# A change to a kernel

A Trainium2 kernel in raw Bass. Each change is traced through the code before it is run; then its result is given, and at the end why.

## The inputs

The reference program's inputs, by name, type and shape:

~~~text
L0_attn_x: float32 [4, 1024, 128]
L0_attn_w_kv_down: float32 [128, 128]
L0_attn_w_kv_up: float32 [128, 2048]
L0_attn_w_q: float32 [128, 1024]
L0_attn_w_out: float32 [1024, 128]
L0_ffn_w_gate: float32 [352, 128]
L0_ffn_w_up: float32 [352, 128]
L0_ffn_w_down: float32 [128, 352]
L1_attn_wq: float32 [128, 128]
L1_attn_bq: float32 [128]
L1_attn_wk: float32 [128, 128]
L1_attn_bk: float32 [128]
L1_attn_wv: float32 [128, 128]
L1_attn_bv: float32 [128]
L1_attn_wo: float32 [128, 128]
L1_attn_bo: float32 [128]
L1_attn_rel_bias: float32 [32, 16]
L1_ffn_W1: float32 [512, 128]
L1_ffn_b1: float32 [512]
L1_ffn_W2: float32 [128, 512]
L1_ffn_b2: float32 [128]
~~~

## The kernel

This version passes the check below. Parts that the changes do not touch are left out, as marked.

~~~python
from contextlib import ExitStack
import concourse.bass as bass
from concourse import mybir
F32 = mybir.dt.float32
F32R = mybir.dt.float32r
BF16 = mybir.dt.bfloat16
I32 = mybir.dt.int32
ALU = mybir.AluOpType
ACT = mybir.ActivationFunctionType
AX = mybir.AxisListType
ds = bass.ds
P = 128
RING = 3
SLOT = 1024
BANK = 512
FP4_BLOCK = 16
NEG = -1e30
def two_layers(nc, x, w_kv_down, w_kv_up, w_q, w_out, w_gate, w_up, w_down,
               wq1, bq1, wk1, bk1, wv1, bv1, wo1, bo1, rel_bias, W1, b1, W2, b2, onehot, out):
    B, T, C = x.shape
    TILES = B * T // P
    TPB = T // P
    HD = w_q.shape[1]
    PAIRS = HD // P
    HS = 64
    I = w_gate.shape[0]
    IC = [(0, P), (P, P), (2 * P, I - 2 * P)]
    EPS = 1e-5
    with ExitStack() as ctx:
        def sb(name, shape, dt=F32, pool=ctx):
            return pool.enter_context(nc.sbuf_tensor(name, shape, dt))
        def psum(name, shape, dt=F32):
            return ctx.enter_context(nc.psum_tensor(name, shape, dt))
        def sem(name):
            return ctx.enter_context(nc.semaphore(name))
# ... lines 36 to 39 left out
        x_tok = sb("x_tok", [P, TILES, C])
# ... lines 41 to 43 left out
        HEADS = rel_bias.shape[1]
        HD1 = C // HEADS
        QUADS = HEADS // 4
        HALF = P // 2
        PAIR_MM = 48
        SHIFT = PAIR_MM
        NZ = B * QUADS
        F = W1.shape[0]
        FC = F // P
        SPAN = 3 * P
        PARTS = 3
        BAND_W = HALF + 112
        x_from = lambda f: HALF * (1 - f)
        m_from = lambda f: 16 + HALF * (1 - f)
        q_hi, q_lo, k_hi, k_lo = (nc.dram_tensor(n, (B, C, T), F32).ap() for n in ("q_hi", "q_lo", "k_hi", "k_lo"))
# ... lines 59 to 68 stand in the diff
            s0 = lambda name, shape, dt=F32: sb(name, shape, dt, L0)
            latT = s0("latT", [P, TILES * P])
            xqT = s0("xqT", [C, TILES * P])
# ... lines 72 to 78 left out
            A = ExitStack()
            with A:
                sa = lambda name, shape, dt=F32: sb(name, shape, dt, A)
                xn_tok = sa("xn_tok", [P, TILES, C])
                xq_tok = sa("xq_tok", [P, T])
                tmp_u = sa("tmp_u", [P, T])
                tmp_e = sa("tmp_e", [P, T])
                tmp_s = sa("tmp_s", [P, T])
                stat = sa("stat", [P, 6, TILES])
                blk = sa("blk", [P, 4, T // FP4_BLOCK])
                wkd = sa("wkd", [C, P])
                wgu_raw = sa("wgu_raw", [P, 6, C])
                wd_raw = sa("wd_raw", [P, I])
                w4_raw = sa("w4_raw", [P, 4, C])
                W1_raw = sa("W1_raw", [P, F])
                W2_raw = sa("W2_raw", [P, F])
# ... lines 95 to 105 stand in the diff
                offs = sa("offs", [HEADS, 2, 2, SPAN])
                rest = sa("rest", [HEADS, 2, SPAN])
                flip = sa("flip", [P, 2, P])
                x_part = sa("x_part", [HEADS, 2, PARTS, SPAN], BF16)
                m_part = sa("m_part", [HEADS, 2, SPAN], BF16)
                dcol = sa("dcol", [HEADS, 4])
                dcol_r = sa("dcol_r", [HEADS, 2], F32R)
                steps_sb = sa("steps_sb", [HEADS, 2, 2 * T], F32R)
                x_in = [sem(f"x_in{b}") for b in range(B)]
# ... lines 115 to 124 left out
                grp_free = sem("grp_free")
                w1_in = sem("w1_in")
                bias_in = sem("bias_in")
# ... lines 128 to 150 stand in the diff
                    return [xq_tok, tmp_u, tmp_e, tmp_s][b][:, :].rearrange("p (t c) -> p t c", c=C)
                assert B == 4
                LN_FIRST = 3 * B + 2 * B
                def fp4(dve, src, dst, nblk, done):
                    n = nblk * FP4_BLOCK
                    v = lambda a: a.rearrange("p (k j) -> p k j", j=FP4_BLOCK)
                    wide = lambda a: a.unsqueeze(2).broadcast_to([P, nblk, FP4_BLOCK])
                    amax, scale, rs, inv = (blk[:, r, 0:nblk] for r in range(4))
                    fp4_steps(dve, v(src), v(dst), v(tmp_u[:, 0:n]), tmp_e[:, 0:n], tmp_u[:, 0:n], tmp_s[:, 0:n],
                              v(tmp_s[:, 0:n]), amax, scale, rs, inv, wide, q_step, lambda k: done + k)
                    return done + FP4_OPS
                @blockA.sync
                def _(sp):
                    for b in range(B):
                        sp.dma_start(x_tok[:, b * TPB:(b + 1) * TPB, :], x_v[:, b * TPB:(b + 1) * TPB, :]).then_inc(x_in[b], 16)
# ... lines 166 to 168 left out
                    sp.dma_start(wo_all[:, :, :], w_out.rearrange("(g r) n -> r g n", r=P)).then_inc(w_in, 16)
                    for i, w in enumerate((wq1, wk1, wv1, wo1)):
                        sp.dma_start(w4_raw[:, i, :], w).then_inc(w1_in, 16)
# ... lines 172 to 178 stand in the diff
                        sp.dma_start(m_vals.ap()[diag].rearrange("a h n -> h a n"), m_part[:, diag, :]).then_inc(bias_out, 16)
                    sp.wait_ge(steps_set, 4)
                    for j in range(TPB):
# ... lines 182 to 187 stand in the diff
                def _(pool):
                    nc.gpsimd.memset(wgu_raw[:, :, :], 0.0).then_inc(wgu_clear, 1)
                    nc.gpsimd.memset(ident[:, :], 0.0).then_inc(pool_ready, 1)
# ... lines 191 to 194 left out
                    nc.gpsimd.affine_select(out=ident[:, :], in_=ident[:, :], compare_op=ALU.not_equal, fill=1.0,
                                            base=0, pattern=[[-1, P]], channel_multiplier=1).then_inc(pool_ready, 1)
                    for a in range(2):
                        own = slice(a * HS, (a + 1) * HS)
                        pool.wait_ge(fold_set, 2 + 2 * a)
                        nc.gpsimd.affine_select(out=fold[own, :, :], in_=fold[own, :, :], compare_op=ALU.not_equal, fill=1.0,
                                                base=0, pattern=[[HS, 2], [-1, P]], channel_multiplier=1).then_inc(fold_set, 1)
                        nc.gpsimd.affine_select(out=causal[own, :, :], in_=causal[own, :, :], compare_op=ALU.is_ge, fill=NEG,
                                                base=0, pattern=[[HS, 2], [-1, P]], channel_multiplier=1).then_inc(fold_set, 1)
                    pool.wait_ge(fold_set, 6)
                    nc.gpsimd.memset(ones[:, :], 1.0).then_inc(flip_step, 1)
                    nc.gpsimd.memset(flip[:, :, :], 0.0).then_inc(flip_step, 1)
                    pool.wait_ge(flip_step, 2)
                    for a in range(2):
                        half = flip[a * HALF:(a + 1) * HALF, :, :]
                        nc.gpsimd.affine_select(out=half, in_=half, compare_op=ALU.not_equal, fill=1.0,
# ... lines 211 to 261 stand in the diff
                    def quantise(b):
# ... lines 263 to 275 stand in the diff
                            dve.wait_ge(d_step, 2)
# ... lines 277 to 282 stand in the diff
                    dve.wait_ge(gu_in, 96)
                    q = fp4(dve, wgu_raw[:, :, :].rearrange("p k c -> p (k c)"), wgu_raw[:, :, :].rearrange("p k c -> p (k c)"), 6 * C // FP4_BLOCK, q)
                    q = fp4(dve, wd_raw[:, :], wd_raw[:, :], I // FP4_BLOCK, q)
                @blockA.scalar
                def _(act):
# ... lines 288 to 290 left out
                    for i, w in enumerate((w_gate, w_up)):
# ... lines 292 to 296 left out
                    layer_norm_scalar(nc, act, xn_tok, sqbuf, stat, eps_col, (B, TPB, C), ln_step, sq_done, std_done)
                    act.wait_ge(w1_in, 96)
                    for i, (junk, w) in enumerate(((ta, W1_raw), (tb, W2_raw))):
# ... lines 300 to 309 stand in the diff
                            nc.scalar.activation(asum[:, :], bank[:, 0:2], ACT.Copy).then_inc(grp_free, 1)
                        elif kind == "w1":
                            nc.scalar.activation(W1T[:, :], bank, ACT.Copy).then_inc(grp_free, 1)
                        elif kind == "w2":
                            nc.scalar.activation(W2T[:, :, :], bank.rearrange("p (k c) -> p k c", c=C), ACT.Copy).then_inc(grp_free, 1)
                        elif kind == "down":
                            nc.scalar.activation(wdT[:, 0:2, :], bank[:, 0:2 * P].rearrange("p (k c) -> p k c", c=C), ACT.Copy)
                            nc.scalar.activation(wdT[0:IC[2][1], 2, :], bank[0:IC[2][1], 2 * P:3 * P], ACT.Copy).then_inc(grp_free, 1)
                        elif kind in ("gate", "up"):
                            o = 0 if kind == "gate" else I
                            nc.scalar.activation(wguT[:, o:o + I], bank[:, 0:I], ACT.Copy).then_inc(grp_free, 1)
                        else:
                            dst = {"xn": xnT, "lat": latT, "xq": xqT}[kind]
                            nc.scalar.activation(dst[:, at:at + BANK], bank, ACT.Copy).then_inc(grp_free, 1)
                @blockA.tensor
                def _(pe):
                    pe.wait_ge(pool_ready, 3)
                    for g, (kind, b, h) in enumerate(groups):
                        bank = banks[g % 8]
                        if g >= 8:
                            pe.wait_ge(grp_free, g - 7)
                        if kind == "bias":
                            pe.wait_ge(bias_in, 32)
                            last = nc.tensor.matmul(bank[0:HEADS, 0:SPAN], rb[:, :], oh[:, b, :], start=True, stop=True)
                        elif kind == "w4":
# ... lines 335 to 338 left out
                        elif kind == "abs":
                            pe.wait_ge(flip_step, 2)
# ... lines 341 to 347 stand in the diff
                            pe.wait_ge(ln_step, LN_FIRST + 2 * (b + 1))
                            for j in range(4):
                                last = nc.tensor.transpose(bank[:, j * P:(j + 1) * P], xn_tok[:, b * TPB + 4 * h + j, :], ident[:, :])
                        elif kind == "lat":
                            pe.wait_ge(grp_free, g - 1)
                            last = nc.tensor.matmul(bank, wkd[:, :], xnT[:, b * T + h * BANK:b * T + (h + 1) * BANK], start=True, stop=True)
                        elif kind == "xq":
# ... lines 355 to 358 left out
                        elif kind in ("gate", "up"):
                            pe.wait_ge(q_step, FP4_OPS * (B + 1))
                            for j, (o, n) in enumerate(IC):
                                last = nc.tensor.transpose(bank[:, o:o + n], wgu_raw[0:n, (0 if kind == "gate" else 3) + j, :], ident[0:n, 0:n])
                        else:
                            pe.wait_ge(q_step, FP4_OPS * (B + 2))
# ... lines 365 to 368 left out
            with Bx:
# ... lines 370 to 450 left out
                def ffn_ops(dve, it):
# ... lines 452 to 455 left out
                    amax, scale, rs, inv = (hblk[:, r, :] for r in range(4))
# ... lines 457 to 507 left out
                def _(pe):
# ... lines 509 to 530 left out
                    def body(b, g, it):
# ... lines 532 to 606 left out
                        def down():
# ... lines 608 to 712 left out
                def _(dve):
# ... lines 714 to 721 left out
                    def body(b, g, it):
# ... lines 723 to 773 left out
                        xt = x_tok[:, ds(it, 1), :].rearrange("p a c -> p (a c)")
# ... lines 775 to 779 left out
                        xt = x_tok[:, ds(b * TPB, TPB), :]
# ... lines 781 to 784 left out
        with L1:
# ... lines 786 to 790 left out
            with D:
                sd = lambda name, shape, dt=F32: sb(name, shape, dt, D)
                qs = [sd(f"qs{s}", [P, 2, T], F32R) for s in range(2)]
                ks = [sd(f"ks{s}", [P, 2, T], F32R) for s in range(2)]
# ... lines 795 to 802 left out
                bsum = sd("bsum", [P, 2, C])
# ... lines 804 to 806 left out
                h_sb = [se(f"h_sb{r}", [P, FC, BANK]) for r in range(2)]
# ... lines 808 to 817 left out
                for s in range(2, QUADS):
                    qs.append(sd(f"qs{s}", [P, 2, T], F32R))
                    ks.append(sd(f"ks{s}", [P, 2, T], F32R))
# ... lines 821 to 825 left out
                ln1 = sem("ln1_step")
                sq1 = sem("sq1_done")
                std1 = sem("std1_done")
# ... lines 829 to 834 stand in the diff
                up_free = sem("up_free")
                dn_full = sem("dn_full")
                dn_free = sem("dn_free")
# ... lines 838 to 845 left out
                qk_in = [sem(f"qk_in{s}") for s in range(QUADS)]
# ... lines 847 to 895 left out
                FT = B * T // BANK
# ... lines 897 to 904 left out
                def ln_at(name):
                    k = LN_ORDER.index(name)
                    return sum(LN_OPS[n[0]] for n in LN_ORDER[:k + 1])
                def ring_claim(eng, b, pos):
                    eng.wait_ge(free1[pos % RING], FREE1 + AHEAD + b * PER_ROW + pos // RING)
                    return slot[pos % RING]
                def ring_filled(eng, b, pos):
                    eng.wait_ge(full1[pos % RING], AHEAD + b * PER_ROW + pos // RING + 1)
                def ring_freed(eng, b, pos):
                    eng.wait_ge(free1[pos % RING], FREE1 + AHEAD + b * PER_ROW + pos // RING + 1)
# ... lines 915 to 938 left out
                    return band_at(x_from(f), (kt, kt + 1), c)
                blockD = D.enter_context(nc.Block())
# ... lines 941 to 951 stand in the diff
                            o = a * HALF + r * HD1
                            eng.dma_start(dst[o:o + HD1, :, :].bitcast(F32),
                                          t[ds(b, 1), g * 4 * HD1:(g + 1) * 4 * HD1, :].rearrange("b (h m d) t -> m d (b h) t", m=2, d=HD1)[a]).then_inc(qk_in[g], 16)
                @blockD.sync
                def _(sp):
                    load = lambda b, g: (load_rows(sp, qs[g], b, g, (q_hi, q_hi, q_lo, q_lo)), load_rows(sp, ks[g], b, g, (k_hi, k_lo, k_hi, k_lo)))
                    def shift(s, use):
                        sp.wait_ge(misc_free, use + 1)
                        for a in range(2):
                            o = a * HALF + SHIFT
                            sp.dma_start(qs[s][o:o + 1, :, :].bitcast(F32).rearrange("a h (i t) -> a (h i) t", t=P),
                                         nmT[2 * TPB * a:2 * TPB * (a + 1), :].bitcast(F32)).then_inc(shift_in, 16)
                    with nc.allow_non_contiguous_dma(reason="a bias to one value a partition, once"):
                        sp.dma_start(bqk[:, 0:1], bq1.unsqueeze(1)).then_inc(cb_in, 16)
                        sp.dma_start(bqk[:, 1:2], bk1.unsqueeze(1)).then_inc(cb_in, 16)
                        sp.dma_start(b1_col[:, :], b1.rearrange("(k p) -> p k", p=P)).then_inc(cb_in, 16)
                    sp.dma_start(bv_row[:, :], bv1.unsqueeze(0).broadcast_to([P, C])).then_inc(cb_in, 16)
# ... lines 969 to 974 stand in the diff
                            for f in range(2):
                                for diag, x0, x1 in ((0, m_from(f), P), (1, P, m_from(f) + BAND_W)):
                                    sp.dma_start(bandT[own, f, :, x0 - m_from(f):x1 - m_from(f)],
                                                 bass.AP(m_vals, (2 * diag + a) * HEADS // 2 * SPAN + f * HALF + x0,
                                                         [[1, HALF], [SPAN, HEADS // 2], [1, x1 - x0]])).then_inc(band_in, 16)
                                for diag, x0, x1 in ((1, x_from(f), P), (0, P, x_from(f) + BAND_W)):
                                    sp.dma_start(band[own, f, :, :, x0 - x_from(f):x1 - x_from(f)].rearrange("r h k x -> r (h k) x"),
                                                 bass.AP(x_vals, (2 * diag + a) * HEADS // 2 * PARTS * SPAN + f * HALF + x0,
                                                         [[1, HALF], [SPAN, HEADS // 2 * PARTS], [1, x1 - x0]])).then_inc(band_in, 16)
                    def save(b):
                        for m, (hi, lo) in enumerate(((q_hi, q_lo), (k_hi, k_lo))):
# ... lines 986 to 1000 stand in the diff
                    for g in range(2, QUADS):
                        fixed_rows(sp, g)
                        load(0, g)
                    shift(0, 0)
                    def one(z, b, g, r, at, first, last):
                        nxt = None if first else ahead(b, g, QUADS - 1)
                        if nxt is not None:
                            ring_filled(sp, r, at["x", 0])
                            load(*nxt)
                        if not last:
                            shift((g + 1) % QUADS, nm_use(z + 1))
                        if g == 0 and not first:
                            ring_freed(sp, r, at["out"])
                            sp.dma_start(out[ds(b - 1, 1)].rearrange("b (t p) c -> p (b t) c", p=P), x_tok[:, ds((b - 1) * TPB, TPB), :]).then_inc(out_done, 16)
                        if last:
                            ring_freed(sp, r, at["out"])
                            sp.dma_start(out[B - 1:B].rearrange("b (t p) c -> p (b t) c", p=P), x_tok[:, b * TPB:(b + 1) * TPB, :]).then_inc(out_done, 16)
                    quads(sp, one)
                    sp.wait_ge(out_done, 16 * B)
                @blockD.gpsimd
                def _(pool):
# ... lines 1022 to 1025 left out
                    nc.gpsimd.tensor_tensor(bsum[:, 0, :], bsum[:, 0, :], bsum[:, 1, :], ALU.add).then_inc(bsum_set, 1)
                    pool.wait_ge(bsum_set, 1)
                    for b in range(B):
                        for m in range(2):
# ... lines 1030 to 1038 stand in the diff
                    pool.wait_ge(v4_set, 2)
                    for s in range(2):
                        nc.gpsimd.memset(v4[s][:, :, :, HD1:HD1 + 1], 1.0).then_inc(v4_set, 1)
                    pool.wait_ge(v4_set, 4)
# ... lines 1043 to 1048 stand in the diff
                            pool.wait_ge(av_done, AV0 + AV * z + AV)
                            stage(*nxt)
                    quads(pool, one)
                @blockD.tensor
                def _(pe):
                    for s in range(2):
                        pe.nop().then_inc(full1[s], 1)
                    for _ in range(AV0):
                        pe.nop().then_inc(av_done, 1)
                    def turned(b):
                        pos = c_at["T", b]
                        pe.wait_ge(ln1, ln_at(f"C{b}"))
# ... lines 1061 to 1064 left out
                    def queries_or_keys(kind, b):
                        pos = c_at[kind, b]
                        ring_freed(pe, 0, c_at["T", b])
                        ps = ring_claim(pe, 0, pos)
                        for h in range(2):
                            last_ = nc.tensor.matmul(ps[:, h * BANK:(h + 1) * BANK], w4T[:, "QK".index(kind), :], xnT[:, b * T + h * BANK:b * T + (h + 1) * BANK],
# ... lines 1071 to 1075 left out
                        for t in range(TPB):
                            last_ = nc.tensor.matmul(ps[:, t * P:(t + 1) * P], xnT[:, b * T + t * P:b * T + (t + 1) * P], w4T[:, 2, :], start=True, stop=True)
                        last_.then_inc(full1[pos % RING], 1)
# ... lines 1079 to 1084 stand in the diff
                            pe.wait_ge(up_free, FC * t + FC)
                            if t:
                                pe.wait_ge(dn_free, t)
                        for f in range(FC):
                            last_ = nc.tensor.matmul(misc[:, j * P:(j + 1) * P], h_sb[t % 2][:, f, j * P:(j + 1) * P], W2T[:, f, :], start=(f == 0), stop=(f == FC - 1))
                        if j == 3:
                            last_.then_inc(dn_full, 1)
                    def m_score(b, pos, loads, g, u):
                        s = g
                        p, i, h = m_unit(u)
                        if u == 0:
                            pe.wait_ge(qk_in[g], 16 * (FIXED + LOADS * (loads + 1)))
                        ps = ring_claim(pe, b, pos)
                        folds = [(f, m_band(i, h, f)) for f in range(2) if m_band(i, h, f)]
                        for a in range(2):
                            own = slice(a * HALF, a * HALF + PAIR_MM)
                            last_ = nc.tensor.matmul(ps[:, a * BANK:(a + 1) * BANK], qs[s][own, p, i * P:(i + 1) * P], ks[s][own, p, h * BANK:(h + 1) * BANK],
# ... lines 1102 to 1108 left out
                    def nm_transpose(z):
                        pe.wait_ge(nm_ready, z + 1)
                        at = misc
                        if isinstance(z, int) and z == 0:
                            pe.wait_ge(up_free, FC * FT)
# ... lines 1114 to 1154 left out
                    def one(z, b, g, r, at, first, last):
# ... lines 1156 to 1218 left out
                def _(act):
                    def square(b):
                        act.wait_ge(ln1, ln_at(f"A{b}"))
                        if b == 3:
                            act.wait_ge(ln1, ln_at("B0"))
                        nc.scalar.activation(sq[b % 3][:, :, :], xn_tok[:, b * TPB:(b + 1) * TPB, :], ACT.Square).then_inc(sq1, 1)
                    def root(b):
                        own = slice(b * TPB, (b + 1) * TPB)
                        act.wait_ge(ln1, ln_at(f"B{b}"))
                        nc.scalar.activation(stat[:, 4, own], stat[:, 3, own], ACT.Sqrt, bias=eps_col[:, 0:1]).then_inc(std1, 1)
                    def copy_turned(b):
                        pos = c_at["T", b]
                        ring_filled(act, 0, pos)
                        nc.scalar.activation(xnT[:, b * T:(b + 1) * T], slot[pos % RING][:, :], ACT.Copy).then_inc(free1[pos % RING], 1)
                    def copy_qk(m, b):
                        pos = c_at["QK"[m], b]
                        ring_filled(act, 0, pos)
                        scale = HD1 ** -0.5 if m == 0 else 1.0
                        if b:
                            act.wait_ge(lo_done, 2 * (b - 1) + m + 1)
                        if b > 1:
                            act.wait_ge(qk_saved[b % 2][m], 32)
                        nc.scalar.activation(qk_f[m][:, :], slot[pos % RING][:, :], ACT.Identity, bias=bqk[:, m:m + 1], scale=scale).then_inc(qk_evac[m], 1)
# ... lines 1242 to 1244 left out
                        act.nop().then_inc(free1[pos % RING], 1)
                    def gelu(t, f):
# ... lines 1247 to 1249 left out
                        nc.scalar.activation(h_sb[t % 2][:, f, :], ymain[:, :], ACT.Gelu, bias=b1_col[:, f:f + 1]).then_inc(up_free, 1)
# ... lines 1251 to 1253 left out
                    nc.scalar.activation(bqk[:, 0:1], bqk[:, 0:1], ACT.Copy, scale=HD1 ** -0.5).then_inc(bq_scaled, 1)
# ... lines 1255 to 1264 left out
                    copy_qk(0, 1)
                    copy_qk(1, 1)
                    copy_turned(2)
# ... lines 1268 to 1273 stand in the diff
                    for t in range(FT):
                        for f in range(FC):
                            gelu(t, f)
                    act.nop().then_inc(y_copied, 1)
                    def one(z, b, g, r, at, first, last):
                        def copy_y(c):
# ... lines 1280 to 1282 left out
                            nc.scalar.activation(y_raw[c][:, :], ymain[:, :], ACT.Copy).then_inc(y_copied, 1)
                        def copy_yT():
                            ring_filled(act, r, at["yT"])
                            nc.scalar.activation(y_T[:, :], slot[at["yT"] % RING][:, :], ACT.Copy).then_inc(free1[at["yT"] % RING], 1)
# ... lines 1287 to 1302 left out
                def _(dve):
# ... lines 1304 to 1323 left out
                    def ln(name):
                        kind, b = name[0], int(name[1])
# ... lines 1326 to 1328 left out
                        if kind == "A":
                            nc.vector.tensor_reduce(stat[:, 0, own], x_tok[:, own, :], AX.X, ALU.add).then_inc(ln1, 1)
                            dve.wait_ge(ln1, n + 1)
                            nc.vector.tensor_scalar(stat[:, 1, own], stat[:, 0, own], 1.0 / C, None, ALU.mult).then_inc(ln1, 1)
                            dve.wait_ge(ln1, n + 2)
                            nc.vector.tensor_tensor(xn_tok[:, own, :], x_tok[:, own, :], wide(stat[:, 1, own]), ALU.subtract).then_inc(ln1, 1)
                        elif kind == "B":
                            dve.wait_ge(sq1, b + 1)
                            nc.vector.tensor_reduce(stat[:, 2, own], sq[b % 3][:, :, :], AX.X, ALU.add).then_inc(ln1, 1)
                            dve.wait_ge(ln1, n + 1)
                            nc.vector.tensor_scalar(stat[:, 3, own], stat[:, 2, own], 1.0 / C, None, ALU.mult).then_inc(ln1, 1)
                        else:
                            dve.wait_ge(std1, b + 1)
                            nc.vector.reciprocal(stat[:, 5, own], stat[:, 4, own]).then_inc(ln1, 1)
                            dve.wait_ge(ln1, n + 1)
                            nc.vector.tensor_tensor(xn_tok[:, own, :], xn_tok[:, own, :], wide(stat[:, 5, own]), ALU.mult).then_inc(ln1, 1)
                    def add_bias_v(b):
# ... lines 1346 to 1348 left out
                        ring_filled(dve, 0, pos)
                        nc.vector.tensor_tensor(v_all[:, b * TPB:(b + 1) * TPB, :], slot[pos % RING][:, :].rearrange("p (t c) -> p t c", c=C),
# ... lines 1351 to 1367 stand in the diff
                            add_down(k // FC - 1)
                        for u in m_in_cycle(k):
# ... lines 1370 to 1373 left out
                    add_down(FT - 1)
                    def one(z, b, g, r, at, first, last):
                        def normalise(z, g, c, use):
                            dve.wait_ge(misc_full, use + 1)
                            y_v = misc[:, :].rearrange("p (t j d) -> p t j d", j=4, d=32)
                            nc.vector.reciprocal(sum_inv[:, :].rearrange("p (t j) -> p t j", j=4), y_v[:, :, :, HD1]).then_inc(inv_step, 1)
                            dve.wait_ge(inv_step, 2 * z + c + 1)
                            nc.vector.tensor_tensor(y_tok[:, 4 * c:4 * c + 4, 32 * g:32 * g + 32].rearrange("p t (j d) -> p t j d", d=HD1), y_v[:, :, :, 0:HD1],
# ... lines 1382 to 1387 stand in the diff
                                .then_inc(free1[at["out"] % RING], 1)
                        for n in range(XT):
# ... lines 1390 to 1407 left out
def layer_norm_vector(nc, dve, x, xn, sqbuf, stat, dims, step, squared, rooted, arrived=None, after=None):
    B, TPB, C = dims
    rows = [slice(b * TPB, (b + 1) * TPB) for b in range(B)]
    wide = lambda a: a.unsqueeze(2).broadcast_to([P, TPB, C])
    n = 0
    for b, r in enumerate(rows):
        if arrived:
            dve.wait_ge(arrived[b], 16)
        nc.vector.tensor_reduce(stat[:, 0, r], x[:, r, :], AX.X, ALU.add).then_inc(step, 1)
        dve.wait_ge(step, n + 1)
        nc.vector.tensor_scalar(stat[:, 1, r], stat[:, 0, r], 1.0 / C, None, ALU.mult).then_inc(step, 1)
        dve.wait_ge(step, n + 2)
        nc.vector.tensor_tensor(xn[:, r, :], x[:, r, :], wide(stat[:, 1, r]), ALU.subtract).then_inc(step, 1)
        n += 3
    for b, r in enumerate(rows):
        dve.wait_ge(squared, b + 1)
        nc.vector.tensor_reduce(stat[:, 2, r], sqbuf(b), AX.X, ALU.add).then_inc(step, 1)
        dve.wait_ge(step, n + 1)
        nc.vector.tensor_scalar(stat[:, 3, r], stat[:, 2, r], 1.0 / C, None, ALU.mult).then_inc(step, 1)
        n += 2
    for b, r in enumerate(rows):
        dve.wait_ge(rooted, b + 1)
        nc.vector.reciprocal(stat[:, 5, r], stat[:, 4, r]).then_inc(step, 1)
        dve.wait_ge(step, n + 1)
        nc.vector.tensor_tensor(xn[:, r, :], xn[:, r, :], wide(stat[:, 5, r]), ALU.mult).then_inc(step, 1)
# ... lines 1433 to 1435 left out
def layer_norm_scalar(nc, act, xn, sqbuf, stat, eps_col, dims, step, squared, rooted):
    B, TPB, _ = dims
    rows = [slice(b * TPB, (b + 1) * TPB) for b in range(B)]
    for b, r in enumerate(rows):
        act.wait_ge(step, 3 * (b + 1))
        nc.scalar.activation(sqbuf(b), xn[:, r, :], ACT.Square).then_inc(squared, 1)
    for b, r in enumerate(rows):
        act.wait_ge(step, 3 * B + 2 * (b + 1))
        nc.scalar.activation(stat[:, 4, r], stat[:, 3, r], ACT.Sqrt, bias=eps_col[:, 0:1]).then_inc(rooted, 1)
FP4_OPS = 10
SHRINK = 1.0 + 2.0 ** -22
def fp4_steps(dve, src, dst, u3, e, u, t, t3, amax, scale, rs, inv, wide, step, at, into=None):
# ... lines 1448 to 1497 left out
~~~

## The check

Each version is built for the chip and then run in the instruction-level simulator with its race detector on. The run must end, and the outputs must be finite and agree with the reference within bounds. A version can fail by a data race, a semaphore race, a deadlock, NaN or inf, wrong values, a read of memory that it has not written, or a refusal by the build. The simulator fills memory that was never written with NaN and refuses most reads of bytes that still belong to an earlier tile.

## Change 1, to the kernel above

~~~diff
--- before.py
+++ after.py
@@ -59,10 +59,12 @@
         step_rows = nc.dram_tensor("step_rows", (HEADS, 16, T), F32).ap()
         x_vals = nc.dram_tensor("x_vals", (2, 2, HEADS // 2, PARTS, SPAN), BF16)
         m_vals = nc.dram_tensor("m_vals", (2, 2, HEADS // 2, SPAN), BF16)
+        hot_rows = nc.dram_tensor("hot_rows", (16, T), F32).ap()
+        one_row = nc.dram_tensor("one_row", (1, T), F32).ap()
         w4T = sb("w4T", [C, 4, P])
         W1T = sb("W1T", [C, F])
         W2T = sb("W2T", [P, FC, C])
-        rows = sb("rows", [P, 2 * T])
+        tinv = sb("tinv", [P, 2])
         flipb = sb("flipb", [P, 2, P], BF16)
         L0 = ExitStack()
         with L0:
@@ -95,11 +97,12 @@
                 absum = sa("absum", [P, 2])
                 asum = sa("asum", [P, 2])
                 tscale = sa("tscale", [P, 2])
-                tinv = sa("tinv", [P, 2])
+                ncol = sa("ncol", [HEADS, 2])
+                hot = sa("hot", [16, T])
+                one = sa("one", [1, T])
                 ones = sa("ones", [P, P])
                 ta = sa("ta", [P, F])
                 tb = sa("tb", [P, F])
-                tc_ = sa("tc", [P, F])
                 rb = sa("rb", [32, HEADS])
                 oh = sa("oh", [32, 2, SPAN])
                 vals = sa("vals", [HEADS, 2, SPAN])
@@ -128,23 +131,24 @@
                 flip_step = sem("flip_step")
                 rows_step = sem("rows_step")
                 wq_scaled = sem("wq_scaled")
-                off_step = sem("off_step")
+                off_act = sem("off_act")
+                rest_step = sem("rest_step")
+                hot_saved = sem("hot_saved")
                 bias_out = sem("bias_out")
                 abs_done = sem("abs_done")
                 t_scaled = sem("t_scaled")
-                t_step = sem("ternary_step")
                 d_step = sem("d_step")
                 steps_set = sem("steps_set")
                 steps_saved = sem("steps_saved")
                 x_v = x.rearrange("b (t p) c -> p (b t) c", p=P)
                 banks = [slot[0][:, 0:BANK], slot[0][:, BANK:], slot[1][:, 0:BANK], slot[1][:, BANK:],
                          tbank[0][:, :], tbank[1][:, :], ybank[0][:, :], ybank[1][:, :]]
-                groups = [("bias", 0, 0), ("bias", 1, 0), ("w4", 0, 0)]
+                groups = [("bias", 0, 0), ("bias", 1, 0), ("w4", 0, 0), ("w1", 0, 0), ("w2", 0, 0)]
                 for b in range(B):
                     groups += [("xn", b, 0), ("xn", b, 1), ("lat", b, 0), ("lat", b, 1), ("xq", b, 0), ("xq", b, 1)]
                     if b == 0:
                         groups += [("abs", 0, 0)]
-                groups += [("w1", 0, 0), ("w2", 0, 0), ("gate", 0, 0), ("up", 0, 0), ("down", 0, 0)]
+                groups += [("gate", 0, 0), ("up", 0, 0), ("down", 0, 0)]
                 group_at = {g: n for n, g in enumerate(groups)}
                 blockA = A.enter_context(nc.Block())
                 def sqbuf(b):
@@ -172,7 +176,10 @@
                     sp.dma_start(W1_raw[:, :].rearrange("p (k c) -> p k c", c=C), W1.rearrange("(k p) c -> p k c", p=P)).then_inc(w1_in, 16)
                     sp.dma_start(W2_raw[:, :], W2).then_inc(w1_in, 16)
                     sp.wait_ge(w_in, 64)
-                    sp.wait_ge(off_step, 8)
+                    sp.wait_ge(rows_step, 5)
+                    sp.dma_start(hot_rows, hot[:, :]).then_inc(hot_saved, 16)
+                    sp.dma_start(one_row, one[:, :]).then_inc(hot_saved, 16)
+                    sp.wait_ge(off_act, 8)
                     for diag in range(2):
                         sp.dma_start(x_vals.ap()[diag].rearrange("a h k n -> h a (k n)"),
                                      x_part[:, diag, :, :].rearrange("h k n -> h (k n)")).then_inc(bias_out, 16)
@@ -182,6 +189,7 @@
                         for r in range(2):
                             o = T - j * P
                             sp.dma_start(step_rows[:, TPB * r + j, :], steps_sb[:, r, o:o + T].bitcast(F32)).then_inc(steps_saved, 16)
+                    sp.wait_ge(hot_saved, 32)
                     sp.wait_ge(bias_out, 64)
                     sp.wait_ge(steps_saved, 16 * 2 * TPB)
                 @blockA.gpsimd
@@ -211,51 +219,21 @@
                                                 base=-(P - 1), pattern=[[HALF, 2], [1, P]], channel_multiplier=1).then_inc(flip_step, 1)
                     pool.wait_ge(flip_step, 4)
                     nc.gpsimd.tensor_copy(flipb[:, :, :], flip[:, :, :])
-                    nc.gpsimd.memset(rows[:, :], 0.0).then_inc(rows_step, 1)
-                    qrow = rows[:, 0:T].rearrange("p (i t) -> p i t", t=P)
-                    for n, o in enumerate((32, 40, HALF + 32, HALF + 40)):
-                        pool.wait_ge(rows_step, n + 1)
-                        nc.gpsimd.affine_select(out=qrow, in_=qrow, compare_op=ALU.not_equal, fill=1.0, base=-o,
+                    nc.gpsimd.memset(one[:, :], 1.0).then_inc(rows_step, 1)
+                    nc.gpsimd.memset(hot[:, :], 0.0).then_inc(rows_step, 1)
+                    hrow = hot[:, :].rearrange("p (i t) -> p i t", t=P)
+                    for n in range(2):
+                        pool.wait_ge(rows_step, 2 + n)
+                        nc.gpsimd.affine_select(out=hrow, in_=hrow, compare_op=ALU.not_equal, fill=1.0, base=-n * TPB,
                                                 pattern=[[-1, TPB], [0, P]], channel_multiplier=1).then_inc(rows_step, 1)
-                    for a in range(2):
-                        pool.wait_ge(rows_step, 5 + a)
-                        nc.gpsimd.affine_select(out=rows[:, T:2 * T], in_=rows[:, T:2 * T], compare_op=ALU.not_equal, fill=1.0, base=-(a * HALF + SHIFT),
-                                                pattern=[[0, T]], channel_multiplier=1).then_inc(rows_step, 1)
+                    pool.wait_ge(rows_step, 4)
+                    for r in range(2):
+                        nc.gpsimd.memset(steps_sb[:, r, 0:T].bitcast(F32), 0.0).then_inc(steps_set, 1)
+                    pool.nop().then_inc(rows_step, 1)
                     pool.wait_ge(w_in, 64)
                     nc.gpsimd.tensor_scalar(wq_all[:, :], wq_all[:, :], HS ** -0.5, None, ALU.mult).then_inc(wq_scaled, 1)
-                    pool.wait_ge(rows_step, 7)
                     pool.wait_ge(wq_scaled, 1)
-                    pool.wait_ge(grp_free, group_at["bias", 1, 0] + 1)
-                    for diag, at in ((0, SPAN - 2), (1, 0)):
-                        nc.gpsimd.tensor_scalar(offs[:, diag, :, :], vals[:, :, :], vals[:, 0, at:at + 1], None, ALU.subtract).then_inc(off_step, 1)
-                    pool.wait_ge(off_step, 2)
-                    nc.gpsimd.tensor_copy(m_part[:, :, :], offs[:, :, 1, :]).then_inc(off_step, 1)
-                    nc.gpsimd.tensor_copy(x_part[:, :, 0, :], offs[:, :, 0, :]).then_inc(off_step, 1)
-                    pool.wait_ge(off_step, 4)
-                    nc.gpsimd.tensor_tensor(rest[:, :, :], offs[:, :, 0, :], x_part[:, :, 0, :], ALU.subtract).then_inc(off_step, 1)
-                    pool.wait_ge(off_step, 5)
-                    nc.gpsimd.tensor_copy(x_part[:, :, 1, :], rest[:, :, :]).then_inc(off_step, 1)
-                    pool.wait_ge(off_step, 6)
-                    nc.gpsimd.tensor_tensor(rest[:, :, :], rest[:, :, :], x_part[:, :, 1, :], ALU.subtract).then_inc(off_step, 1)
-                    pool.wait_ge(off_step, 7)
-                    nc.gpsimd.tensor_copy(x_part[:, :, 2, :], rest[:, :, :]).then_inc(off_step, 1)
-                    pool.wait_ge(t_scaled, 2)
-                    for i, w in enumerate((W1_raw, W2_raw)):
-                        inv = tinv[:, i:i + 1]
-                        if i:
-                            pool.wait_ge(t_step, 5)
-                        nc.gpsimd.tensor_scalar(ta[:, :], w[:, :], inv, 0.5, ALU.mult, ALU.is_gt).then_inc(t_step, 1)
-                        nc.gpsimd.tensor_scalar(tb[:, :], w[:, :], inv, -0.5, ALU.mult, ALU.is_lt).then_inc(t_step, 1)
-                        pool.wait_ge(t_step, 5 * i + 2)
-                        nc.gpsimd.tensor_tensor(tc_[:, :], ta[:, :], tb[:, :], ALU.subtract).then_inc(t_step, 1)
-                        pool.wait_ge(t_step, 5 * i + 3)
-                        nc.gpsimd.tensor_tensor(ta[:, :], tc_[:, :], w[:, :], ALU.subtract).then_inc(t_step, 1)
-                        pool.wait_ge(t_step, 5 * i + 4)
-                        nc.gpsimd.tensor_tensor(w[:, :], ta[:, :], w[:, :], ALU.add).then_inc(t_step, 1)
-                    pool.wait_ge(d_step, 4)
-                    for r in range(2):
-                        nc.gpsimd.memset(steps_sb[:, r, 0:T].bitcast(F32), 0.0).then_inc(steps_set, 1)
-                        nc.gpsimd.tensor_scalar(steps_sb[:, r, T:2 * T], ones[0:HEADS, 0:1].broadcast_to([HEADS, T]), dcol[:, 2 + r:3 + r], None, ALU.mult).then_inc(steps_set, 1)
+                    pool.wait_ge(steps_set, 4)
                 @blockA.vector
                 def _(dve):
                     q = [0]
@@ -263,13 +241,9 @@
                         dve.wait_ge(ln_step, LN_FIRST + 2 * (b + 1))
                         if b:
                             dve.wait_ge(grp_full, group_at["xq", b - 1, 1] + 1)
-                        if b == 2:
-                            dve.wait_ge(grp_free, group_at["abs", 0, 0] + 1)
-                            nc.vector.tensor_scalar(tscale[:, :], asum[:, :], 1.0 / (F * C), 1e-8, ALU.mult, ALU.max).then_inc(t_scaled, 1)
-                            dve.wait_ge(t_scaled, 1)
-                            nc.vector.reciprocal(tinv[:, :], tscale[:, :]).then_inc(t_scaled, 1)
-                        if b == 3:
-                            dve.wait_ge(off_step, 1)
+                        if b == 1:
+                            dve.wait_ge(off_act, 6)
+                            nc.vector.tensor_tensor(rest[:, :, :], offs[:, :, 0, :], x_part[:, :, 0, :], ALU.subtract).then_inc(rest_step, 1)
                             nc.vector.tensor_copy(dcol[:, 1:2], offs[:, 0, 0, 0:1]).then_inc(d_step, 1)
                             dve.wait_ge(d_step, 1)
                             nc.vector.tensor_copy(dcol_r[:, 0:1], dcol[:, 1:2]).then_inc(d_step, 1)
@@ -277,6 +251,17 @@
                             nc.vector.tensor_copy(dcol[:, 2:3], dcol_r[:, 0:1].bitcast(F32)).then_inc(d_step, 1)
                             dve.wait_ge(d_step, 3)
                             nc.vector.tensor_tensor(dcol[:, 3:4], dcol[:, 1:2], dcol[:, 2:3], ALU.subtract).then_inc(d_step, 1)
+                            dve.wait_ge(flip_step, 2)
+                            dve.wait_ge(d_step, 4)
+                            for r in range(2):
+                                nc.vector.tensor_scalar(steps_sb[:, r, T:2 * T], ones[0:HEADS, 0:1].broadcast_to([HEADS, T]), dcol[:, 2 + r:3 + r], None, ALU.mult)                                    .then_inc(steps_set, 1)
+                        if b == 2:
+                            dve.wait_ge(off_act, 7)
+                            nc.vector.tensor_tensor(rest[:, :, :], rest[:, :, :], x_part[:, :, 1, :], ALU.subtract).then_inc(rest_step, 1)
+                            dve.wait_ge(grp_free, group_at["abs", 0, 0] + 1)
+                            nc.vector.tensor_scalar(tscale[:, :], asum[:, :], 1.0 / (F * C), 1e-8, ALU.mult, ALU.max).then_inc(t_scaled, 1)
+                            dve.wait_ge(t_scaled, 1)
+                            nc.vector.reciprocal(tinv[:, :], tscale[:, :]).then_inc(t_scaled, 1)
                         q[0] = fp4(dve, xn_tok[:, b * TPB:(b + 1) * TPB, :].rearrange("p t c -> p (t c)"), xq_tok[:, :], T // FP4_BLOCK, q[0])
                     layer_norm_vector(nc, dve, x_tok, xn_tok, sqbuf, stat, (B, TPB, C), ln_step, sq_done, std_done, x_in, quantise)
                     q = q[0]
@@ -300,10 +285,23 @@
                         nc.scalar.activation(junk[:, :], w[:, :], ACT.Abs, accum_out=absum[:, i:i + 1]).then_inc(abs_done, 1)
                     for g, (kind, b, h) in enumerate(groups):
                         bank = banks[g % 8]
+                        at = b * T + h * BANK
+                        if (kind, b, h) in (("xn", 1, 0), ("xn", 2, 0)):
+                            act.wait_ge(rest_step, b)
+                            nc.scalar.activation(x_part[:, :, b, :], rest[:, :, :], ACT.Copy).then_inc(off_act, 1)
                         act.wait_ge(grp_full, g + 1)
-                        at = b * T + h * BANK
                         if kind == "bias":
                             nc.scalar.activation(vals[:, b, :], bank[0:HEADS, 0:SPAN], ACT.Copy).then_inc(grp_free, 1)
+                            if b == 1:
+                                act.wait_ge(grp_free, g + 1)
+                                for diag, o in ((0, SPAN - 2), (1, 0)):
+                                    nc.scalar.activation(ncol[:, diag:diag + 1], vals[:, 0, o:o + 1], ACT.Copy, scale=-1.0).then_inc(off_act, 1)
+                                act.wait_ge(off_act, 2)
+                                for diag in range(2):
+                                    nc.scalar.activation(offs[:, diag, :, :], vals[:, :, :], ACT.Identity, bias=ncol[:, diag:diag + 1]).then_inc(off_act, 1)
+                                act.wait_ge(off_act, 4)
+                                nc.scalar.activation(x_part[:, :, 0, :], offs[:, :, 0, :], ACT.Copy).then_inc(off_act, 1)
+                                nc.scalar.activation(m_part[:, :, :], offs[:, :, 1, :], ACT.Copy).then_inc(off_act, 1)
                         elif kind == "w4":
                             nc.scalar.activation(w4T[:, :, :], bank.rearrange("p (k c) -> p k c", c=P), ACT.Copy).then_inc(grp_free, 1)
                         elif kind == "abs":
@@ -341,7 +339,6 @@
                             pe.wait_ge(abs_done, 2)
                             last = nc.tensor.matmul(bank[:, 0:2], ones[:, :], absum[:, :], start=True, stop=True)
                         elif kind in ("w1", "w2"):
-                            pe.wait_ge(t_step, 5 if kind == "w1" else 10)
                             for i in range(FC):
                                 last = nc.tensor.transpose(bank[:, i * P:(i + 1) * P], (W1_raw if kind == "w1" else W2_raw)[:, i * P:(i + 1) * P], ident[:, :])
                         elif kind == "xn":
@@ -829,6 +826,7 @@
                 qk_evac = [sem(f"{n}_evac") for n in "qk"]
                 lo_done = sem("lo_done")
                 qk_saved = [[sem(f"{n}_saved{s}") for n in "qk"] for s in range(2)]
+                t_step = sem("ternary_step")
                 bsum_set = sem("bsum_set")
                 x_biased = sem("x_biased")
                 up_full = sem("up_full")
@@ -941,11 +939,11 @@
                 def fixed_rows(eng, g):
                     for a in range(2):
                         o = a * HALF + 32
-                        eng.dma_start(qs[g][o:o + 16, :, :].bitcast(F32), rows[o:o + 16, 0:T].unsqueeze(1).broadcast_to([16, 2, T])).then_inc(qk_in[g], 16)
+                        eng.dma_start(qs[g][o:o + 16, :, :].bitcast(F32), hot_rows.unsqueeze(1).broadcast_to([16, 2, T])).then_inc(qk_in[g], 16)
                         eng.dma_start(ks[g][o:o + 16, :, :].bitcast(F32), step_rows[4 * g:4 * g + 4, :, :].rearrange("(h m) r t -> m r h t", m=2)[a])\
                             .then_inc(qk_in[g], 16)
                         o = a * HALF + SHIFT
-                        eng.dma_start(ks[g][o:o + 1, :, :].bitcast(F32), rows[o:o + 1, T:2 * T].unsqueeze(1).broadcast_to([1, 2, T])).then_inc(qk_in[g], 16)
+                        eng.dma_start(ks[g][o:o + 1, :, :].bitcast(F32), one_row.unsqueeze(1).broadcast_to([1, 2, T])).then_inc(qk_in[g], 16)
                 def load_rows(eng, dst, b, g, parts):
                     for a in range(2):
                         for r, t in enumerate(parts):
@@ -969,6 +967,7 @@
                     sp.dma_start(bsum[:, 0, :], bo1.unsqueeze(0).broadcast_to([P, C])).then_inc(cb_in, 16)
                     sp.dma_start(bsum[:, 1, :], b2.unsqueeze(0).broadcast_to([P, C])).then_inc(cb_in, 16)
                     fixed_rows(sp, 0)
+                    fixed_rows(sp, 1)
                     with nc.allow_non_contiguous_dma(reason="rows of a table, once"):
                         for a in range(2):
                             own = slice(a * HALF, (a + 1) * HALF)
@@ -986,15 +985,9 @@
                             sp.wait_ge(lo_done, 2 * b + m + 1)
                             sp.dma_start(hi[b], qk_out[b % 2][m][0][:, :].bitcast(F32)).then_inc(qk_saved[b % 2][m], 16)
                             sp.dma_start(lo[b], qk_out[b % 2][m][1][:, :].bitcast(F32)).then_inc(qk_saved[b % 2][m], 16)
-                    save(0)
-                    fixed_rows(sp, 1)
-                    for m in range(2):
-                        sp.wait_ge(qk_saved[0][m], 32)
-                    load(0, 0)
-                    save(1)
+                    for b in range(B):
+                        save(b)
                     load(0, 1)
-                    save(2)
-                    save(3)
                     for m in range(2):
                         for s in range(2):
                             sp.wait_ge(qk_saved[s][m], 64)
@@ -1030,9 +1023,6 @@
                             pool.wait_ge(qk_evac[m], 2 * b + 2)
                             nc.gpsimd.tensor_tensor(qk_out[b % 2][m][1][:, :], qk_f[m][:, :], qk_out[b % 2][m][0][:, :].bitcast(F32), ALU.subtract)\
                                 .then_inc(lo_done, 1)
-                        pool.wait_ge(ln1, ln_at(f"A{b}"))
-                        xt = x_tok[:, b * TPB:(b + 1) * TPB, :]
-                        nc.gpsimd.tensor_tensor(xt, xt, bsum[:, 0:1, :].broadcast_to([P, TPB, C]), ALU.add).then_inc(x_biased, 1)
                     pool.wait_ge(lo_done, 2 * B)
                     for s in range(2):
                         nc.gpsimd.memset(v4[s][:, :, :, :], 0.0).then_inc(v4_set, 1)
@@ -1043,6 +1033,10 @@
                     ring_freed(pool, 0, c_at["V", 0])
                     stage(0, 0)
                     stage(0, 1)
+                    pool.wait_ge(dn_free, FT)
+                    for b in range(B):
+                        xt = x_tok[:, b * TPB:(b + 1) * TPB, :]
+                        nc.gpsimd.tensor_tensor(xt, xt, bsum[:, 0:1, :].broadcast_to([P, TPB, C]), ALU.add).then_inc(x_biased, 1)
                     def one(z, b, g, r, at, first, last):
                         nxt = ahead(b, g, 2)
                         if nxt is not None:
@@ -1079,6 +1073,10 @@
                     def up(t, f):
                         if FC * t + f:
                             pe.wait_ge(up_free, FC * t + f)
+                        else:
+                            pe.wait_ge(t_step, 5)
+                        if (t, f) == (1, 0):
+                            pe.wait_ge(t_step, 10)
                         nc.tensor.matmul(ymain[:, :], W1T[:, f * P:(f + 1) * P], xnT[:, t * BANK:(t + 1) * BANK], start=True, stop=True).then_inc(up_full, 1)
                     def down(t, j):
                         if j == 0:
@@ -1268,6 +1266,8 @@
                     root(3)
                     copy_qk(0, 2)
                     copy_qk(1, 2)
+                    load_rows(act, qs[0], 0, 0, (q_hi, q_hi, q_lo, q_lo))
+                    load_rows(act, ks[0], 0, 0, (k_hi, k_lo, k_hi, k_lo))
                     copy_turned(3)
                     copy_qk(0, 3)
                     copy_qk(1, 3)
@@ -1351,17 +1351,29 @@
                                                 bv_row[:, :].unsqueeze(1).broadcast_to([P, TPB, C]), ALU.add).then_inc(free1[pos % RING], 1)
                     def add_down(t):
                         dve.wait_ge(dn_full, t + 1)
-                        dve.wait_ge(x_biased, t // 2 + 1)
                         xt = x_tok[:, 4 * t:4 * t + 4, :]
                         nc.vector.tensor_tensor(xt, misc[:, :].rearrange("p (t c) -> p t c", c=C), xt, ALU.add).then_inc(dn_free, 1)
-                    for name in ("A0", "A1", "B0", "C0", "B1", "A2", "C1", "B2"):
+                    def ternary(i):
+                        w, inv = (W1T[:, :], W2T[:, :, :].rearrange("p k c -> p (k c)"))[i], tinv[:, i:i + 1]
+                        above, below = (h_sb[i][:, f, :] for f in range(2))
+                        nc.vector.tensor_scalar(above, w, inv, 0.5, ALU.mult, ALU.is_gt).then_inc(t_step, 1)
+                        nc.vector.tensor_scalar(below, w, inv, -0.5, ALU.mult, ALU.is_lt).then_inc(t_step, 1)
+                        dve.wait_ge(t_step, 5 * i + 2)
+                        nc.vector.tensor_tensor(above, above, below, ALU.subtract).then_inc(t_step, 1)
+                        dve.wait_ge(t_step, 5 * i + 3)
+                        nc.vector.tensor_tensor(above, above, w, ALU.subtract).then_inc(t_step, 1)
+                        dve.wait_ge(t_step, 5 * i + 4)
+                        nc.vector.tensor_tensor(w, above, w, ALU.add).then_inc(t_step, 1)
+                    for name in ("A0", "A1", "B0", "C0", "B1", "A2", "C1", "B2", "A3"):
                         ln(name)
+                    ternary(0)
                     add_bias_v(0)
-                    for name in ("A3", "C2", "B3"):
+                    for name in ("C2", "B3"):
                         ln(name)
                     add_bias_v(1)
                     ln("C3")
                     add_bias_v(2)
+                    ternary(1)
                     add_bias_v(3)
                     for k in range(CYCLES):
                         if k and k % FC == 0:
@@ -1382,6 +1394,7 @@
                                                     sum_inv[:, :].rearrange("p (t j) -> p t j", j=4).unsqueeze(3).broadcast_to([P, 4, 4, HD1]),
                                                     ALU.mult).then_inc(misc_free, 1)
                         def add_out(b):
+                            dve.wait_ge(x_biased, B)
                             ring_filled(dve, r, at["out"])
                             xt = x_tok[:, ds(b * TPB, TPB), :]
                             nc.vector.tensor_tensor(xt, slot[at["out"] % RING][:, :].rearrange("p (t c) -> p t c", c=C), xt, ALU.add)\
~~~

### Trace

1. The hunks, in order.
   - New DRAM `hot_rows`, `one_row`; `rows` goes; `tinv` moves to the outer pool.
   - In A, `ncol`, `hot`, `one` arrive and `tc_` goes. `off_step` gives way to `off_act`, `rest_step`, `hot_saved`. `w1`, `w2` become groups 3 and 4.
   - SP saves `hot` and `one`, waits `off_act` 8, and later waits `hot_saved` 32.
   - Pool builds `hot`/`one` and zeroes half of `steps_sb`; its offset and ternary work goes.
   - DVE takes the `rest` subtractions and the other half of `steps_sb`, and its `dcol` ops move from `b == 3` to `b == 1`; ACT takes `ncol`, `offs`, `x_part`, `m_part`.
   - PE drops the `t_step` wait on `w1`/`w2`.
   - In D, `t_step` is recreated. `fixed_rows` reads DRAM, and `fixed_rows(sp, 1)` moves earlier. The four saves run in a row. ACT issues the (0,0) loads. Pool's `x_tok` bias add moves behind `dn_free`. `up` waits `t_step`, DVE gets `ternary`, and `add_out` waits `x_biased`.

2. Constant rows. `memset(one)` gives `rows_step` 1 and `memset(hot)` gives 2. The selects wait 2 and 3 and give 3 and 4. The nop follows `wait_ge(rows_step, 4)`, so 5 proves all four done even though a nop is no completion signal for work in flight. The select expression is p - i - 8n, so row i and row 8+i hold 1 in block i, as rows 32+i and 40+i did. Shapes [16,2,T] and [1,2,T] match the destinations. SP waits `hot_saved` 32 before block A ends, so D reads landed DRAM.

3. `steps_sb`. Pool writes columns 0:T, DVE writes T:2T: disjoint. Each adds two to `steps_set`, and both waits ask for the full 4, so no subset can satisfy them. DVE reads `ones` after `flip_step` 2, which follows the `ones` memset in Pool order, and reads `dcol` after `d_step` 4.

4. Offset chain on ACT. Group 1 frees at `grp_free` 2 and ACT waits `g + 1` = 2 before reading `vals`. The two `ncol` ops give `off_act` 2, `offs` 4, `x_part[:, :, 0, :]` 5, `m_part` 6; self-waits at 2 and 4 cover each reader. Column SPAN-2 for diag 0 and column 0 for diag 1 are the old choices, and adding the negated value is the same subtraction. DVE in `quantise(1)` waits 6, writes `rest`, gives `rest_step` 1. ACT before ("xn",1,0) waits 1 and gives 7. DVE in `quantise(2)` waits 7, so overwriting `rest` in place follows ACT's read; it gives 2, and ACT gives 8. SP waits 8.

5. Can that chain lock? ACT reaches group 1 after `layer_norm_scalar`, whose last wait is `3 * B + 2 * B`, reached before DVE's third loop calls `quantise`. Groups number bias 0,1; w4 2; w1 3; w2 4; xn/lat/xq of row 0 at 5..10; abs 11; row 1 at 12..17; xn(2,0) at 18. `quantise(1)` needs `grp_full` 11 and `off_act` 6, both available without its own result. `quantise(2)` needs `grp_full` 18. PE gets there once `quantise(1)` is finished, and ACT at 12 needs only `rest_step` 1, issued before that call's fp4. ACT at 18 needs `rest_step` 2, which `quantise(2)` issues before waiting for abs (`grp_free` 12, already past). No cycle.

6. Group shifts. `lat` h=0 at g=7 waits `grp_free` 6, meaning group 5 copied; h=1 at g=8 waits 7, group 6. The total stays 5+25+3 = 33. Does PE read `W1_raw` before it lands? ACT's `w1_in` wait is 96; PE's own wait would be in the left-out `w4` lines. Six DMAs share that semaphore, so a sound wait for `w4_raw` is for 96; those lines decide this and are not printed. The raw weights are now never overwritten, so ACT's Abs read cannot collide.

7. Space. `rows` frees 8192 bytes; `hot` and `one` take 8192 in A while `tc_` goes. No growth of note.

8. Ternary in D. `W1T` is [128,512]; `h_sb[i][:, f, :]` is [128,512] and the flattened `W2T` is the same. `tinv` is a ones-matmul result, equal on every partition, so transposing first does not change an element. Waits 5i+2, +3, +4 order each read. `up(0,0)` waits 5, so `gelu(0, ·)` writes `h_sb[0]` after the scratch use. `up(1,0)` waits 10 before any `gelu(1, ·)`. `down(0, ·)` reads `W2T`: is it behind 10? The PE cycle loop is left out, so the call order cannot be read. DVE runs `ternary(1)` ahead of `add_bias_v(3)` and all score units, so ring slots also hold PE back.

9. LN order. The calls are still A0 A1 B0 C0 B1 A2 C1 B2 A3 C2 B3 C3, so `ln_at` counts keep their meaning. Neither ternary waits on another engine.

10. ACT's load of (0,0). It reads row 0 of the four DRAM tensors. `copy_qk(0, 2)` and `copy_qk(1, 2)` each wait `qk_saved[0][m]` 32, just before. Save(2) cannot feed that count since it needs those copies. Full increments reach `qk_in[0]` from SP and ACT, and PE waits for the sum.

11. SP's `load(0, 1)` lost its `qk_saved[0][m]` 32 wait, and DMAs on one queue are not ordered, as the Trainium skill's page on DMA says ("Two DMAs through the same engine are not ordered"). Is it a race? Save(2) waits `lo_done` 5 and 6. Pool gives those after `qk_evac[m]` 2·2+2 = 6, reached only after ACT's `copy_qk(m, 2)`, which waited `qk_saved[0][m]` 32. So row 0's DRAM has landed before SP passes save(2), for both m. The order is indirect but complete.

12. `fixed_rows(sp, 1)` writes partitions 32..48 of each half, apart from the loaded rows 0..31 and from the `nm` row of `qs`. Its sources are finished DRAM.

13. Bias add. `add_down` updates `x_tok` with no Pool writer near it; the LN reads precede it on DVE. Pool waits `dn_free` 8 after `stage(0, 1)`, then adds. FFN needs nothing further from Pool, so this blocks nobody. `add_out` waits `x_biased` 4, all four adds, and the output DMA follows `add_out`. The sum is only reordered.

14. Weighing: no fault appears in printed lines. The riskiest access is SP's `load(0, 1)` reading row 0 after its direct wait vanished; `act.wait_ge(qk_saved[b % 2][m], 32)`, reached through `lo_done`, closes it. Residual doubt sits in the hidden `w4` wait, the PE cycle order for `W2T`, and what else shares the `h_sb` bytes. The forecast is a pass.

Verdict before the run: it passes the check (chance of passing: 83 in 100).

### Result

The version passed the check. It also gave the right result on a Trainium2 chip.

## Why change 1 passed

A near version failed with a data race:

~~~text
RaceCondition: Single-core race (core 0)
WRITE(h_sb1) without proper synchronization with prior op READ(h_sb1) which is DVE instruction #1426, but this WRITE is only synchronized with DVE instructions through #1421.
Prior Instruction I-8781 : DVE TensorTensor wait:S[ternary_step]>=9 out=[dt.float32@W2T_set:[[512, 128], [1, 512]]] in=[dt.float32@h_sb1_set:[[2048, 128], [1, 512]], dt.float32@W2T_set:[[512, 128], [1, 512]]] op=AluOpType.add  update:S[ternary_step]++1
[cut]
~~~

From that version to this one:

~~~diff
--- before.py
+++ after.py
@@ -1076,4 +1076,6 @@
                         else:
                             pe.wait_ge(t_step, 5)
+                        if (t, f) == (1, 0):
+                            pe.wait_ge(t_step, 10)
                         nc.tensor.matmul(ymain[:, :], W1T[:, f * P:(f + 1) * P], xnT[:, t * BANK:(t + 1) * BANK], start=True, stop=True).then_inc(up_full, 1)
                     def down(t, j):
@@ -1082,6 +1084,4 @@
                             if t:
                                 pe.wait_ge(dn_free, t)
-                            else:
-                                pe.wait_ge(t_step, 10)
                         for f in range(FC):
                             last_ = nc.tensor.matmul(misc[:, j * P:(j + 1) * P], h_sb[t % 2][:, f, j * P:(j + 1) * P], W2T[:, f, :], start=(f == 0), stop=(f == FC - 1))
~~~

`ternary(1)` borrows `h_sb[1][:, 0:2, :]` as scratch while ACT's `gelu(1, f)` will soon write the same buffer. Its last op waits 5·1+4 = 9, reads `above` and takes `t_step` to 10. The new lines `if (t, f) == (1, 0):` / `pe.wait_ge(t_step, 10)` hold `up(1, 0)`. The code's `then_inc(up_full, 1)` passes that order to ACT, provided `gelu` waits on `up_full` in lines left out. So the first write of `h_sb[1]` follows the scratch read.

The near version put the wait of 10 in `down(0, 0)`, so `up(1, 0)` waited only on `up_free` 4. Its message names DVE instruction #1426, I-8781, with `wait:S[ternary_step]>=9`, reading `h_sb1` and writing `W2T`: the fifth op of `ternary(1)`. The unordered writer is not named; likely it is `gelu(1, 0)`. It was synchronised only through #1421. The race also implies that PE issues `up(1, 0)` before `down(0, 0)`, since otherwise the wait in `down` would have covered it. That same order makes the moved wait protect `down`'s reads of `W2T`.

The deciding rule comes from code and message: scratch must be released before the first write that reuses it, not only before the result is read.

The trace in hindsight. The forecast was right, and step 8 decided it: "`up(1,0)` waits 10 before any `gelu(1, ·)`" is the order whose absence the near version reports. Step 14 instead named `load(0, 1)` as riskiest; the chain in step 11 does hold there (`lo_done` 5 and 6, then `qk_evac[m]` 6). Recounted: 5 + 25 + 3 = 33 groups, `FT` 8, six DMAs giving 96. 

Step 6 left the hidden `w4` wait open, and step 8 left the PE cycle order open and guessed that ring slots hold PE back. The near version does not support that guess: the ring slots did not order the write of `h_sb[1]` behind the end of `ternary(1)`. The pass and the chip's right result show no fault from either. The near message goes further: it implies `up(1, 0)` precedes `down(0, 0)`, which closes the `W2T` question.

To carry over. When a change borrows a later stage's buffer as scratch, find the first write by that buffer's owner and check that a wait for the last scratch read lies ahead of it; a wait ahead of the computed result's first reader may come too late.
